# A change to a kernel

A Trainium2 kernel in Tile for eight cores. Each change is traced through the code before it is run; then its result is given, and at the end why.

## The inputs

From the reference program:

~~~python
kernel_name = 'mk_seq_postln_d1_jaxref_r8_99d7b2'
~~~

The reference program's inputs, by name, type and shape, before any split over the cores:

~~~text
L0_attn_x: bfloat16 [32, 256, 128]
L0_attn_qkv_w: bfloat16 [384, 128]
L0_attn_qkv_b: bfloat16 [384]
L0_attn_proj_w: bfloat16 [128, 128]
L0_attn_proj_b: bfloat16 [128]
L0_ffn_ln1_w: bfloat16 [128]
L0_ffn_c_attn_w: bfloat16 [128, 384]
L0_ffn_c_proj_w: bfloat16 [128, 128]
L0_ffn_ln2_w: bfloat16 [128]
L0_ffn_router_w: bfloat16 [128, 8]
L0_ffn_w1: bfloat16 [128, 2048]
L0_ffn_w2: bfloat16 [2048, 128]
~~~

## The kernel

This version passes the check below. Lines that stand in the diff are not repeated here, as marked.

~~~python
import math
import numpy as np
import ml_dtypes
from concourse import mybir
import concourse.bass as bass
BF = mybir.dt.bfloat16
F16 = mybir.dt.float16
F32 = mybir.dt.float32
U32 = mybir.dt.uint32
ALU = mybir.AluOpType
ACTF = mybir.ActivationFunctionType
AX = mybir.AxisListType
NB = 4
SC = 1.0 / math.sqrt(8.0)
EPS = 1e-5
def input_shard_spec():
    return {"L0_attn_x": (("core_a", "core_b", "hbm"), None, None)}
def _consts():
    bf = ml_dtypes.bfloat16
    c = {}
    perm = np.zeros((128, 256), np.float32)
    perm[:, :128] = np.eye(128)
    for i in range(64):
        perm[2 * i + 1, 128 + 2 * i] = -1.0
        perm[2 * i, 128 + 2 * i + 1] = 1.0
    pos = np.arange(256, dtype=np.float64)
    inv = 1.0 / 10000.0 ** (np.arange(0, 8, 2) / 8.0)
    ang = pos[:, None] * inv[None, :]
    cos = np.repeat(np.cos(ang), 2, axis=1)
    sin = np.repeat(np.sin(ang), 2, axis=1)
    cs = np.stack([cos[:, ::1], sin[:, ::1]], 1).reshape(2, 128, 16).transpose(1, 0, 2).reshape(128, 32)
    r = np.arange(128)
    mk = np.zeros((128, 6), np.float32)
    for j in range(2):
        mk[:, j] = (r // 16) % 2 == j
    for j in range(4):
        mk[:, 2 + j] = (r // 8) % 4 == j
    hm = np.zeros((128, 8, 8), np.float32)
    for h in range(8):
        hm[h * 16 : h * 16 + 8, h, :] = 1.0
    iota = np.tile(np.arange(8, dtype=np.float32), (128, 1))
    c["cf"] = np.concatenate([cs, mk, hm.reshape(128, 64), iota], 1).astype(np.float32)
    tri = (r[None, :] >= r[:, None]).astype(np.float32)
    pool = np.zeros((128, 8), np.float32)
    pool[r, r % 8] = 1.0
    ones0 = np.zeros((128, 128), np.float32)
    ones0[0] = 1.0
    c["cb"] = np.concatenate([np.eye(128, dtype=np.float32), perm, ones0], 1).astype(bf)
    c["cb2"] = np.concatenate([np.tile(tri, (1, 4)), pool], 1).astype(bf)
    il = np.zeros((128, 2, 2, 128), np.float16)
    for t in range(2):
        for s in range(2):
            for p in range(128):
                q = 2 * p + s - 128 * t
                if 0 <= q < 128:
                    il[q, t, s, p] = 1.0
    c["ch"] = np.concatenate([np.eye(128, dtype=np.float16), il.reshape(128, 512)], 1)
    return c
def kernel(tc, ins, outs):
    nc = tc.nc
    out = outs[0]
    ins = {k: v[tuple(slice(None) for _ in v.shape)] for k, v in ins.items()}
    x = ins["L0_attn_x"]
    cst = {k: nc.inline_tensor(v, name="c_" + k) for k, v in _consts().items()}
    V, S, G, T, SY = nc.vector, nc.scalar, nc.gpsimd, nc.tensor, nc.sync
# ... lines 66 to 77 stand in the diff
            eng.dma_start(out=t[:], in_=ap)
            return t
        xs = pp.tile([128, 8, 128], BF, name="xs")
        xr = x.rearrange("b (t p) c -> p b t c", p=128)
        xsv = xs[:].rearrange("p (b t) c -> p b t c", t=2)
        SY.dma_start(out=xsv[:, 0], in_=xr[:, 0])
        cb = load("cb", cst["cb"][:, :], [128, 512], BF, S)
        qkvw = cp.tile([128, 3, 128], BF, name="qkvw")
        SY.dma_start(out=qkvw[:], in_=ins["L0_attn_qkv_w"].rearrange("(k p) c -> p k c", p=128))
        braw = cp.tile([1, 512], BF, name="braw")
        qkvb = ins["L0_attn_qkv_b"]
        S.dma_start(out=braw[:, 0:384], in_=qkvb.unsqueeze(0))
        cf = load("cf", cst["cf"][:, :], [128, 110], F32, S)
        ch = load("ch", cst["ch"][:, :], [128, 640], F16)
        cb2 = load("cb2", cst["cb2"][:, :], [128, 520], BF)
        SY.dma_start(out=xsv[:, 1:4], in_=xr[:, 1:4])
        ident, perm, ones0 = cb[:, 0:128], cb[:, 128:384], cb[:, 384:512]
        ident16, ilv = ch[:, 0:128], ch[:, 128:640].rearrange("p (t s q) -> p t s q", t=2, s=2)
        csv, mk, hm, iota8 = cf[:, 0:32].rearrange("p (t k d) -> p t k d", t=2, k=2), cf[:, 32:38], cf[:, 38:102], cf[:, 102:110]
        tri, pool8 = cb2[:, 0:512], cb2[:, 512:520]
        bvcol = cp.tile([128, 1], BF, name="bvcol")
        SY.dma_start(out=bvcol[:], in_=qkvb[256:384].unsqueeze(1))
        pw = cp.tile([128, 128], BF, name="pw")
        SY.dma_start(out=pw[:], in_=ins["L0_attn_proj_w"][:, :])
        pbraw = cp.tile([1, 128], BF, name="pbraw")
        SY.dma_start(out=pbraw[:], in_=ins["L0_attn_proj_b"].unsqueeze(0))
        lnw = cp.tile([128, 2], BF, name="lnw")
        SY.dma_start(out=lnw[:, 0:1], in_=ins["L0_ffn_ln1_w"].unsqueeze(1))
        SY.dma_start(out=lnw[:, 1:2], in_=ins["L0_ffn_ln2_w"].unsqueeze(1))
        caw = cp.tile([128, 384], BF, name="caw")
        SY.dma_start(out=caw[:], in_=ins["L0_ffn_c_attn_w"][:, :])
        cpw = cp.tile([128, 128], BF, name="cpw")
        SY.dma_start(out=cpw[:], in_=ins["L0_ffn_c_proj_w"][:, :])
        rtw = cp.tile([128, 8], BF, name="rtw")
        SY.dma_start(out=rtw[:], in_=ins["L0_ffn_router_w"][:, :])
        w1 = cp.tile([128, 2048], BF, name="w1")
        SY.dma_start(out=w1[:], in_=ins["L0_ffn_w1"][:, :])
        w2 = cp.tile([128, 16, 128], BF, name="w2")
        SY.dma_start(out=w2[:], in_=ins["L0_ffn_w2"].rearrange("(k p) c -> p k c", p=128))
        lnwf = cp.tile([128, 2], F32, name="lnwf")
        mhalf = cp.tile([128, 2], F32, name="mhalf")
        econ = cp.tile([128, 2], F32, name="econ")
        caws = cp.tile([128, 384], F16, name="caws")
        w1s = cp.tile([128, 2048], F16, name="w1s")
        rtws = cp.tile([128, 8], F16, name="rtws")
# ... lines 123 to 398 stand in the diff
                T.matmul(ps[:, k, :], lhsT=caws[:, 128 * k : 128 * k + 128], rhs=xf, start=True, stop=True)
            qk2 = wp.tile([128, 2, 256], F16, name="qk2")
# ... lines 401 to 575 stand in the diff
~~~

## The check

Each version is built for the chip and then run in the instruction-level simulator with its race detector on. The run must end, and the outputs must be finite and agree with the reference within bounds. A version can fail by a data race, a semaphore race, a deadlock, NaN or inf, wrong values, a read of memory that it has not written, or a refusal by the build. The simulator fills memory that was never written with NaN and refuses most reads of bytes that still belong to an earlier tile. Tile gives a tile its slot at its first write; tiles of one tag take their slots in the order in which the code first writes them, while other ready work may be reordered; a deadlock over slots is found when the kernel is built.

## Change 1, to the kernel above

~~~diff
--- before.py
+++ after.py
@@ -66,12 +66,13 @@
     with (
         tc.sbuf_pool(name="const", bufs=1) as cp,
         tc.sbuf_pool(name="pers", bufs=1) as pp,
-        tc.sbuf_pool(name="work", bufs=2) as wp,
+        tc.sbuf_pool(name="work", bufs=3) as wp,
         tc.sbuf_pool(name="ptile", bufs=6) as ptp,
         tc.sbuf_pool(name="hpool", bufs=6) as hp,
         tc.psum_pool(name="psS", bufs=2) as psS,
         tc.psum_pool(name="psA", bufs=1) as psA,
-        tc.psum_pool(name="psM", bufs=3) as psM,
+        tc.psum_pool(name="psM", bufs=2) as psM,
+        tc.psum_pool(name="psZ", bufs=1) as psZ,
     ):
         def load(name, ap, shape, dt, eng=SY):
             t = cp.tile(shape, dt, name=name)
@@ -123,276 +124,301 @@
         sh1 = cp.tile([128, 1], F32, name="sh1")
         sh2 = cp.tile([128, 1], F32, name="sh2")
         brow = cp.tile([128, 512], BF, name="brow")
-        G.memset(brow[:], 0.0)
-        qka, kwa, cna, kq1, kq2, va = [], [], [], [], [], []
-        def setup(i):
-            eng = V if i == 0 else G
-            if i < 2:
-                t = pp.tile([128, 2, 32, 16], F16, name=f"qka{i}")
-                eng.memset(t[:], 0.0)
-                eng.memset(t[:, :, 16:32, 8:9], 1.0)
-                qka.append(t)
-                for lst, nm in ((kwa, "kwa"), (cna, "cna")):
-                    t = pp.tile([128, 2, 16, 16], F16, name=f"{nm}{i}")
-                    G.memset(t[:], 0.0)
-                    lst.append(t)
-            if i < 3:
-                t = pp.tile([128, 2, 4, 256], F16, name=f"kq1{i}")
-                (V if i == 0 else G).memset(t[:], 0.0)
-                kq1.append(t)
-        def setup2(i):
-            t = pp.tile([128, 4, 256], F16, name=f"kq2{i}")
-            G.memset(t[:], 0.0)
-            kq2.append(t)
+        va = []
         for i in range(8):
             t = pp.tile([128, 2, 16, 9], F16, name=f"va{i}")
             va.append(t)
         rl_all = pp.tile([128, 8, 32], F32, name="rl_all")
         xT = pp.tile([128, 8, 128], BF, name="xT")
-        def x_transpose(b):
-            pt = psM.tile([128, 2, 128], BF, name="m")
-            for t in range(2):
-                T.transpose(pt[:, t, :], xs[:, 2 * b + t, :], ident)
-            V.tensor_copy(out=xT[:, 2 * b : 2 * b + 2, :], in_=pt[:])
-        setup(0)
-        V.tensor_copy(out=brow[0:1, 0:256], in_=braw[:, 0:256])
-        V.tensor_scalar(out=brow[0:1, 256:512:2], in0=braw[:, 1:256:2], scalar1=-1.0, scalar2=None, op0=ALU.mult)
-        V.tensor_copy(out=brow[0:1, 257:512:2], in_=braw[:, 0:256:2])
-        x_transpose(0)
         wcat = cp.tile([128, 512], BF, name="wcat")
         wv = cp.tile([128, 128], BF, name="wv")
-        pt = psM.tile([128, 512], F32, name="m")
-        for k in range(2):
-            T.matmul(pt[:, 256 * k : 256 * k + 256], lhsT=qkvw[:, k, :], rhs=perm, start=True, stop=True)
-        for k in range(2):
-            (V.tensor_copy if k == 0 else S.copy)(
-                out=wcat[:].rearrange("p (s k c) -> p k s c", s=2, k=2)[:, k],
-                in_=pt[:].rearrange("p (k s c) -> p k s c", s=2, k=2)[:, k],
-            )
         pwT = cp.tile([128, 128], F16, name="pwT")
         prow = cp.tile([128, 128], F16, name="prow")
-        def prep_wv():
-            pt = psM.tile([128, 128], BF, name="m")
-            T.transpose(pt[:], qkvw[:, 2, :], ident)
-            V.tensor_copy(out=wv[:], in_=pt[:])
-        def prep_late():
-            G.memset(mhalf[:], -0.5)
-            G.memset(econ[:], math.e)
-            G.memset(sh2[:], -20.0)
-            G.memset(prow[:], 0.0)
-            pt = psM.tile([128, 128], BF, name="m")
-            T.transpose(pt[:], pw[:], ident)
-            V.tensor_copy(out=pwT[:], in_=pt[:])
-            pt = psM.tile([1, 128], F32, name="m")
-            T.matmul(pt[:], lhsT=bvcol[:], rhs=pwT[:], start=True, stop=True)
-            V.tensor_tensor(out=prow[0:1, :], in0=pt[:], in1=pbraw[:], op=ALU.add)
-            G.tensor_copy(out=lnwf[:], in_=lnw[:])
-            G.tensor_scalar(out=caws[:], in0=caw[:], scalar1=lnwf[:, 0:1], scalar2=1.0, op0=ALU.mult, op1=ALU.mult)
-        def prep_moe():
-            G.tensor_scalar(out=rtws[:], in0=rtw[:], scalar1=lnwf[:, 1:2], scalar2=1.0, op0=ALU.mult, op1=ALU.mult)
-            for k in range(4):
-                G.tensor_scalar(out=w1s[:, 512 * k : 512 * k + 512], in0=w1[:, 512 * k : 512 * k + 512],
-                                scalar1=lnwf[:, 1:2], scalar2=1.0, op0=ALU.mult, op1=ALU.mult)
-        x1s, xn1T, z2s, xn2T, gates = {}, {}, {}, {}, {}
-        qms, vas = {}, {}
+        qka = [pp.tile([128, 2, 32, 16], F16, name=f"qka{i}") for i in range(2)]
+        kwa = [pp.tile([128, 2, 16, 16], F16, name=f"kwa{i}") for i in range(2)]
+        cna = [pp.tile([128, 2, 16, 16], F16, name=f"cna{i}") for i in range(2)]
+        kq1 = [pp.tile([128, 2, 4, 256], F16, name=f"kq1{i}") for i in range(3)]
+        kq2 = [pp.tile([128, 4, 256], F16, name=f"kq2{i}") for i in range(4)]
+        qms = [pp.tile([128, 2, 2, 256], F16, name=f"qm{i}") for i in range(3)]
+        qm2s = [pp.tile([128, 4, 256], F16, name=f"qm2{i}") for i in range(3)]
+        x1s = [pp.tile([128, 2, 128], F16, name=f"x1{i}") for i in range(4)]
+        xn1T = [pp.tile([128, 2, 128], F16, name=f"xn1T{i}") for i in range(4)]
+        xn2T = [pp.tile([128, 2, 128], F16, name=f"xn2T{i}") for i in range(4)]
+        z2s = [pp.tile([128, 2, 128], F16, name=f"z2{i}") for i in range(4)]
+        gates = [pp.tile([128, 8, 2], F32, name=f"gt{i}") for i in range(4)]
+        fins = [pp.tile([128, 2, 128], BF, name=f"fin{i}") for i in range(4)]
+        everys = [pp.tile([128, 8, 256], BF, name=f"every{i}") for i in range(4)]
+        avs, zps = {}, {}
+        def qka_init(i, eng):
+            eng.memset(qka[i][:], 0.0)
+            eng.memset(qka[i][:, :, 16:32, 8:9], 1.0)
         def rstd(dst, var, n):
             e = wp.tile([128, n], F32, name="rse")
             G.tensor_scalar(out=e[:], in0=var, scalar1=EPS, scalar2=1.0, op0=ALU.add, op1=ALU.mult)
             G.tensor_tensor(out=dst, in0=e[:], in1=mhalf[:, 0:n], op=ALU.pow)
+        def prep_late():
+            G.memset(prow[:], 0.0)
+            G.tensor_copy(out=lnwf[:], in_=lnw[:])
+            pt = psM.tile([128, 128], BF, name="m")
+            T.transpose(pt[:], pw[:], ident)
+            V.tensor_copy(out=pwT[:], in_=pt[:])
+            yield
+            pt = psM.tile([1, 128], F32, name="m")
+            T.matmul(pt[:], lhsT=bvcol[:], rhs=pwT[:], start=True, stop=True)
+            V.tensor_tensor(out=prow[0:1, :], in0=pt[:], in1=pbraw[:], op=ALU.add)
+            G.tensor_scalar(out=caws[:], in0=caw[:], scalar1=lnwf[:, 0:1], scalar2=1.0, op0=ALU.mult, op1=ALU.mult)
+            yield
+        def prep_moe():
+            G.tensor_scalar(out=rtws[:], in0=rtw[:], scalar1=lnwf[:, 1:2], scalar2=1.0, op0=ALU.mult, op1=ALU.mult)
+            for k in range(8):
+                G.tensor_scalar(out=w1s[:, 256 * k : 256 * k + 256], in0=w1[:, 256 * k : 256 * k + 256],
+                                scalar1=lnwf[:, 1:2], scalar2=1.0, op0=ALU.mult, op1=ALU.mult)
+                yield
+        def zero(eng, *aps):
+            for ap in aps:
+                eng.memset(ap, 0.0)
+                yield
         def stageA1(b):
-            pb = b % 2
-            if b > 0:
-                x_transpose(b)
-            qk = qka[pb]
+            qk, kw, cn, kq, vb = qka[b % 2], kwa[b % 2], cna[b % 2], kq1[b % 3], va[b]
             E = V if b == 0 else G
-            kq, vb = kq1[b % 3], va[b]
-            G.memset(vb[:, :, :, 8:9], 1.0)
+            copy = S.copy if b < 2 else V.tensor_copy
+            pt = psM.tile([128, 2, 128], BF, name="m")
+            for t in range(2):
+                T.transpose(pt[:, t, :], xs[:, 2 * b + t, :], ident)
+            V.tensor_copy(out=xT[:, 2 * b : 2 * b + 2, :], in_=pt[:])
+            if b == 0:
+                pt = psM.tile([128, 512], F32, name="m")
+                for k in range(2):
+                    T.matmul(pt[:, 256 * k : 256 * k + 256], lhsT=qkvw[:, k, :], rhs=perm, start=True, stop=True)
+                for k in range(2):
+                    (V.tensor_copy if k == 0 else S.copy)(
+                        out=wcat[:].rearrange("p (s k c) -> p k s c", s=2, k=2)[:, k],
+                        in_=pt[:].rearrange("p (k s c) -> p k s c", s=2, k=2)[:, k],
+                    )
+            yield
             for t in range(2):
                 ps = psM.tile([128, 512], F32, name="m")
                 T.matmul(ps[:], lhsT=xT[:, 2 * b + t, :], rhs=wcat[:], start=True, stop=False)
                 T.matmul(ps[:], lhsT=ones0, rhs=brow[:], start=False, stop=True)
-                t1 = wp.tile([128, 256], F32, name="t1")
-                t2 = wp.tile([128, 256], F32, name="t2")
-                V.tensor_tensor(out=t1[:].rearrange("p (h d) -> p h d", d=8), in0=ps[:, 0:256].rearrange("p (h d) -> p h d", d=8), in1=csv[:, t, 0, :].unsqueeze(1).to_broadcast([128, 32, 8]), op=ALU.mult)
-                V.tensor_tensor(out=t2[:].rearrange("p (h d) -> p h d", d=8), in0=ps[:, 256:512].rearrange("p (h d) -> p h d", d=8), in1=csv[:, t, 1, :].unsqueeze(1).to_broadcast([128, 32, 8]), op=ALU.mult)
-                E.tensor_tensor(
-                    out=qk[:, t, :, 0:8],
-                    in0=t1[:].rearrange("p (h d) -> p h d", d=8),
-                    in1=t2[:].rearrange("p (h d) -> p h d", d=8),
-                    op=ALU.add,
-                )
-            yield
+                t1 = wp.tile([128, 32, 8], F32, name="t1")
+                t2 = wp.tile([128, 32, 8], F32, name="t2")
+                for k, tk in enumerate((t1, t2)):
+                    V.tensor_tensor(
+                        out=tk[:], in0=ps[:, 256 * k : 256 * k + 256].rearrange("p (h d) -> p h d", d=8),
+                        in1=csv[:, t, k, :].unsqueeze(1).to_broadcast([128, 32, 8]), op=ALU.mult)
+                E.tensor_tensor(out=qk[:, t, :, 0:8], in0=t1[:], in1=t2[:], op=ALU.add)
+                if b > 0:
+                    yield
+            if b == 0:
+                pt = psZ.tile([128, 128], BF, name="z")
+                T.transpose(pt[:], qkvw[:, 2, :], ident)
+                S.copy(out=wv[:], in_=pt[:])
+            kk = qk[:, :, 16:32, 0:8]
+            sq = wp.tile([128, 2, 16, 8], F32, name="sq")
+            E.tensor_tensor(out=sq[:], in0=kk, in1=kk, op=ALU.mult)
+            if b > 0:
+                yield
             ps = psM.tile([128, 4, 256], F16, name="m")
             for t in range(2):
                 for k in range(4):
                     T.transpose(
                         ps[:, k, 128 * t : 128 * t + 128],
-                        qk[:, t, 8 * k : 8 * k + 8, :].rearrange("p h e -> p (h e)"),
-                        ident16,
-                    )
+                        qk[:, t, 8 * k : 8 * k + 8, :].rearrange("p h e -> p (h e)"), ident16)
             qkT = wp.tile([128, 4, 256], F16, name="qkT")
-            V.tensor_copy(out=qkT[:], in_=ps[:])
-            yield
-            sq = wp.tile([128, 2, 128], F32, name="sq")
-            kk = qk[:, :, 16:32, 0:8]
-            E.tensor_tensor(out=sq[:].rearrange("p t (h d) -> p t h d", d=8), in0=kk, in1=kk, op=ALU.mult)
+            copy(out=qkT[:], in_=ps[:])
             n1 = wp.tile([128, 32], F32, name="n1")
-            V.tensor_reduce(out=n1[:], in_=sq[:].rearrange("p t (h d) -> p (t h) d", d=8), axis=AX.X, op=ALU.add)
             n2 = wp.tile([128, 32], F32, name="n2")
+            n3 = wp.tile([128, 32], F32, name="n3")
+            V.tensor_reduce(out=n1[:], in_=sq[:].rearrange("p t h d -> p (t h) d"), axis=AX.X, op=ALU.add)
             V.tensor_tensor(out=n2[:], in0=n1[:], in1=n1[:], op=ALU.mult)
-            n3 = wp.tile([128, 32], F32, name="n3")
             V.tensor_scalar(out=n3[:], in0=n2[:], scalar1=40000.0, scalar2=None, op0=ALU.add)
             V.reciprocal(out=n3[:], in_=n3[:])
             V.tensor_tensor(out=n2[:], in0=n2[:], in1=n3[:], op=ALU.mult)
             for t in range(2):
                 E.tensor_tensor(
-                    out=kwa[pb][:, t, :, 0:8],
-                    in0=qk[:, t, 16:32, 0:8],
-                    in1=n2[:, 16 * t : 16 * t + 16].unsqueeze(2).to_broadcast([128, 16, 8]),
-                    op=ALU.mult,
-                )
-            yield
+                    out=kw[:, t, :, 0:8], in0=qk[:, t, 16:32, 0:8],
+                    in1=n2[:, 16 * t : 16 * t + 16].unsqueeze(2).to_broadcast([128, 16, 8]), op=ALU.mult)
+            for g in range(4):
+                (S.copy if b == 0 else G.tensor_copy)(
+                    out=kq[32 * g : 32 * g + 32, :, g, :], in_=qkT[32 * g : 32 * g + 32, 2:4, :])
+            yield
+            if b > 0:
+                yield
             ps = psM.tile([128, 2, 8], F32, name="m")
             for u in range(2):
                 for t in range(2):
-                    T.matmul(
-                        ps[:, u, :],
-                        lhsT=kwa[pb][:, t, 8 * u : 8 * u + 8, :].rearrange("p h e -> p (h e)"),
-                        rhs=pool8, start=(t == 0), stop=(t == 1),
-                    )
+                    T.matmul(ps[:, u, :], lhsT=kw[:, t, 8 * u : 8 * u + 8, :].rearrange("p h e -> p (h e)"),
+                             rhs=pool8, start=(t == 0), stop=(t == 1))
             kg = wp.tile([128, 2, 8, 8], F16, name="kg")
             for u in range(2):
                 V.tensor_tensor(
-                    out=kg[:, u, :, :],
-                    in0=ps[:, u, :].unsqueeze(1).to_broadcast([128, 8, 8]),
-                    in1=hm.rearrange("p (h g) -> p h g", g=8),
-                    op=ALU.mult,
-                )
-            for g in range(4):
-                E.tensor_copy(out=kq[32 * g : 32 * g + 32, :, g, :], in_=qkT[32 * g : 32 * g + 32, 2:4, :])
-            yield
+                    out=kg[:, u, :, :], in0=ps[:, u, :].unsqueeze(1).to_broadcast([128, 8, 8]),
+                    in1=hm.rearrange("p (h g) -> p h g", g=8), op=ALU.mult)
+            if b > 0:
+                yield
             ps = psM.tile([128, 2, 2, 64], F32, name="m")
             for t in range(2):
                 for u in range(2):
-                    T.matmul(
-                        ps[:, t, u, :], lhsT=qkT[:, u, 128 * t : 128 * t + 128],
-                        rhs=kg[:, u, :, :].rearrange("p h g -> p (h g)"), start=True, stop=True,
-                    )
+                    T.matmul(ps[:, t, u, :], lhsT=qkT[:, u, 128 * t : 128 * t + 128],
+                             rhs=kg[:, u, :, :].rearrange("p h g -> p (h g)"), start=True, stop=True)
             V.tensor_reduce(
-                out=cna[pb][:, :, :, 8],
-                in_=ps[:].rearrange("p t u (h g) -> p t (u h) g", g=8),
-                axis=AX.X, op=ALU.max, negate=True,
-            )
-            yield
-            ps = psM.tile([128, 2, 128], F32, name="m")
-            for t in range(2):
-                T.matmul(ps[:, t, :], lhsT=xT[:, 2 * b + t, :], rhs=wv[:], start=True, stop=True)
-            V.tensor_copy(out=vb[:, :, :, 0:8], in_=ps[:].rearrange("p t (h d) -> p t h d", d=8))
-            yield
+                out=cn[:, :, :, 8], in_=ps[:].rearrange("p t u (h g) -> p t (u h) g", g=8),
+                axis=AX.X, op=ALU.max, negate=True)
+            if b > 0:
+                yield
             ps = psM.tile([128, 2, 256], F16, name="m")
             for t in range(2):
                 for u in range(2):
-                    T.transpose(
-                        ps[:, u, 128 * t : 128 * t + 128],
-                        cna[pb][:, t, 8 * u : 8 * u + 8, :].rearrange("p h e -> p (h e)"),
-                        ident16,
-                    )
+                    T.transpose(ps[:, u, 128 * t : 128 * t + 128],
+                                cn[:, t, 8 * u : 8 * u + 8, :].rearrange("p h e -> p (h e)"), ident16)
             qc = wp.tile([128, 2, 256], F16, name="qc")
             V.tensor_tensor(out=qc[:], in0=ps[:], in1=qkT[:, 0:2, :], op=ALU.add)
-            qm = wp.tile([128, 2, 2, 256], F16, name="qm")
             for j in range(2):
-                V.tensor_scalar(out=qm[:, :, j, :], in0=qc[:], scalar1=mk[:, j : j + 1], scalar2=None, op0=ALU.mult)
-            qms[b] = qm
-        def stageB1(b):
-            pb = b % 2
-            av = psA.tile([128, 2, 16, 9], F32, name="av")
-            avs[b] = av
-            qm = qms[b]
-            for u in range(2):
-                for g in range(4):
-                    s = psS.tile([128, 2, 512], F32, name="s")
-                    for kb in range(2):
-                        T.matmul(
-                            s[:, kb, :], lhsT=kq1[b % 3][:, u, g, 128 * kb : 128 * kb + 128],
-                            rhs=qm[:, u, :, :].rearrange("p j q -> p (j q)"), start=True, stop=True,
-                        )
-                    p = ptp.tile([128, 2, 2, 256], BF, name="p")
-                    S.activation(
-                        out=p[:].rearrange("p k j q -> p (k j q)"), in_=s[:].rearrange("p k q -> p (k q)"),
-                        func=ACTF.Exp, bias=sh1[:, 0:1], scale=SC,
-                    )
-                    for j in range(2):
-                        h = 8 * u + 2 * g + j
-                        for qb in range(2):
-                            for kb in range(2):
-                                T.matmul(
-                                    av[:, qb, h, :], lhsT=p[:, kb, j, 128 * qb : 128 * qb + 128],
-                                    rhs=va[b][:, kb, h, :], start=(kb == 0), stop=(kb == 1),
-                                )
-                    yield
-        def attn_norm(av, slot):
+                V.tensor_scalar(out=qms[b % 3][:, :, j, :], in0=qc[:], scalar1=mk[:, j : j + 1], scalar2=None, op0=ALU.mult)
+            ps = psM.tile([128, 2, 128], F32, name="m")
+            for t in range(2):
+                T.matmul(ps[:, t, :], lhsT=xT[:, 2 * b + t, :], rhs=wv[:], start=True, stop=True)
+            copy(out=vb[:, :, :, 0:8], in_=ps[:].rearrange("p t (h d) -> p t h d", d=8))
+            yield
+        def newav(b):
+            avs[b] = psA.tile([128, 2, 16, 9], F32, name="av")
+        def iterB1(b, i):
+            u, g = i // 4, i % 4
+            s = psS.tile([128, 2, 512], F32, name="s")
+            for kb in range(2):
+                T.matmul(s[:, kb, :], lhsT=kq1[b % 3][:, u, g, 128 * kb : 128 * kb + 128],
+                         rhs=qms[b % 3][:, u, :, :].rearrange("p j q -> p (j q)"), start=True, stop=True)
+            p = ptp.tile([128, 2, 2, 256], BF, name="p")
+            S.activation(out=p[:].rearrange("p k j q -> p (k j q)"), in_=s[:].rearrange("p k q -> p (k q)"),
+                         func=ACTF.Exp, bias=sh1[:, 0:1], scale=SC)
+            def later():
+                if i == 0:
+                    newav(b)
+                av = avs[b]
+                for j in range(2):
+                    h = 8 * u + 2 * g + j
+                    for qb in range(2):
+                        for kb in range(2):
+                            T.matmul(av[:, qb, h, :], lhsT=p[:, kb, j, 128 * qb : 128 * qb + 128],
+                                     rhs=va[b][:, kb, h, :], start=(kb == 0), stop=(kb == 1))
+            return later
+        def iterB2(b, i):
+            g, jp = i // 2, i % 2
+            vv, kq = va[4 + b], kq2[b]
+            s = psS.tile([128, 1024], F32, name="s")
+            q2 = qm2s[b % 3][:, 2 * jp : 2 * jp + 2, :]
+            T.matmul(s[:, 0:512].rearrange("p (t j q) -> p t j q", t=2, j=2), lhsT=kq[:, g, 0:128],
+                     rhs=q2.rearrange("p j (t q) -> p t j q", t=2), start=True, stop=True)
+            T.matmul(s[:, 512:768].rearrange("p (j q) -> p j q", j=2), lhsT=kq[:, g, 128:256],
+                     rhs=q2[:, :, 128:256], start=True, stop=True)
+            p = ptp.tile([128, 3, 2, 128], BF, name="p")
+            S.activation(out=p[:].rearrange("p a j q -> p (a j q)"), in_=s[:, 0:768], func=ACTF.Exp, bias=sh2[:, 0:1], scale=SC)
+            if jp == 0:
+                V.tensor_tensor(
+                    out=p[:, 0:3:2, :, :].rearrange("p a j q -> p a (j q)"),
+                    in0=p[:, 0:3:2, :, :].rearrange("p a j q -> p a (j q)"),
+                    in1=tri.rearrange("p (a f) -> p a f", a=2), op=ALU.mult)
+            else:
+                for a in (0, 2):
+                    G.affine_select(
+                        out=p[:, a, :, :], in_=p[:, a, :, :], pattern=[[0, 2], [1, 128]],
+                        compare_op=ALU.is_ge, fill=0.0, base=0, channel_multiplier=-1)
+            def later():
+                if i == 0:
+                    newav(4 + b)
+                av = avs[4 + b]
+                for j in range(2):
+                    h = 4 * g + 2 * jp + j
+                    T.matmul(av[:, 0, h, :], lhsT=p[:, 0, j, :], rhs=vv[:, 0, h, :], start=True, stop=True)
+                    T.matmul(av[:, 1, h, :], lhsT=p[:, 1, j, :], rhs=vv[:, 0, h, :], start=True, stop=False)
+                    T.matmul(av[:, 1, h, :], lhsT=p[:, 2, j, :], rhs=vv[:, 1, h, :], start=False, stop=True)
+            return later
+        def iterD(b, q):
+            xf = xn2T[b][:].rearrange("p t q -> p (t q)")
+            s = psS.tile([128, 4, 256], F32, name="s")
+            for f in range(4):
+                T.matmul(s[:, f, :], lhsT=w1s[:, 128 * (4 * q + f) : 128 * (4 * q + f) + 128], rhs=xf, start=True, stop=True)
+            h = hp.tile([128, 4, 256], F16, name="h")
+            S.activation(out=h[:].rearrange("p f q -> p (f q)"), in_=s[:].rearrange("p f q -> p (f q)"), func=ACTF.Gelu)
+            pr = hp.tile([128, 2, 2, 128], F16, name="pr")
+            def later():
+                ps = psM.tile([128, 2, 2, 128], F32, name="m")
+                for e in range(2):
+                    for t in range(2):
+                        for f in range(2):
+                            T.matmul(ps[:, e, t, :], lhsT=h[:, 2 * e + f, t:256:2],
+                                     rhs=w2[:, 4 * q + 2 * e + f, :], start=(f == 0), stop=(f == 1))
+                V.tensor_tensor(out=pr[:], in0=ps[:],
+                                in1=gates[b][:, 2 * q : 2 * q + 2, :].unsqueeze(3).to_broadcast([128, 2, 2, 128]), op=ALU.mult)
+            def last():
+                if q == 0:
+                    z = psZ.tile([128, 2, 128], F32, name="z") if b % 2 == 0 else psA.tile([128, 2, 128], F32, name="av")
+                    zps[b] = z
+                    for s2 in range(2):
+                        for t in range(2):
+                            T.matmul(z[:, s2, :], lhsT=ilv[:, t, s2, :], rhs=z2s[b][:, t, :], start=(t == 0 and s2 == 0), stop=False)
+                z = zps[b]
+                for e in range(2):
+                    T.matmul(z[:].rearrange("p t c -> p (t c)"), lhsT=ident16, rhs=pr[:, e].rearrange("p t c -> p (t c)"),
+                             start=False, stop=(q == 3 and e == 1))
+            return later, last
+        def attn_norm(av, slot, yT):
             rl = rl_all[:, slot, :].rearrange("p (t h) -> p t h", t=2)
             V.reciprocal(out=rl, in_=av[:, :, :, 8])
             y = wp.tile([128, 2, 128], F16, name="y")
-            for t in range(2):
-                V.tensor_tensor(
-                    out=y[:, t, :].rearrange("p (h d) -> p h d", d=8), in0=av[:, t, :, 0:8],
-                    in1=rl[:, t, :].unsqueeze(2).to_broadcast([128, 16, 8]), op=ALU.mult,
-                )
+            V.tensor_tensor(
+                out=y[:].rearrange("p t (h d) -> p (t h) d", d=8),
+                in0=av[:].rearrange("p t h d -> p (t h) d")[:, :, 0:8],
+                in1=rl_all[:, slot, :].unsqueeze(2).to_broadcast([128, 32, 8]), op=ALU.mult)
+            yield
             ps = psM.tile([128, 2, 128], F16, name="m")
             for t in range(2):
                 T.transpose(ps[:, t, :], y[:, t, :], ident16)
-            yT = wp.tile([128, 2, 128], F16, name="yT")
             V.tensor_copy(out=yT[:], in_=ps[:])
-            return yT
+            yield
         def stats(src):
             st = wp.tile([128, 2, 6], F32, name="st")
             mv = wp.tile([128, 2, 2], F32, name="mv")
             for t in range(2):
                 V.bn_stats(out=st[:, t, :], in_=src[:, t, :])
+            for t in range(2):
                 V.bn_aggr(out=mv[:, t, :], in_=st[:, t, :])
             r = wp.tile([128, 2], F32, name="r")
             rstd(r[:], mv[:, :, 1], 2)
             return mv, r
-        def norm(dst, src, mv, r, eng=None):
-            for t in range(2):
-                (eng or V).tensor_scalar(
-                    out=dst[:, t, :], in0=src[:, t, :], scalar1=mv[:, t, 0:1], scalar2=r[:, t : t + 1],
-                    op0=ALU.subtract, op1=ALU.mult,
-                )
+        def norm(dst, src, mv, r):
+            for t in range(2):
+                V.tensor_scalar(out=dst[:, t, :], in0=src[:, t, :], scalar1=mv[:, t, 0:1], scalar2=r[:, t : t + 1],
+                                op0=ALU.subtract, op1=ALU.mult)
         def stageC1(b):
-            yT = attn_norm(avs[b], 2 * b)
-            yield
-            z = psM.tile([128, 2, 128], F32, name="m")
+            yT = wp.tile([128, 2, 128], F16, name="yT")
+            yield from attn_norm(avs[b], 2 * b, yT)
+            z = psZ.tile([128, 2, 128], F32, name="z")
             for t in range(2):
                 T.matmul(z[:, t, :], lhsT=yT[:, t, :], rhs=pwT[:], start=True, stop=False)
                 T.matmul(z[:, t, :], lhsT=ident, rhs=xs[:, 2 * b + t, :], start=False, stop=False)
                 T.matmul(z[:, t, :], lhsT=ones0, rhs=prow[:], start=False, stop=True)
             mv, r = stats(z)
-            x1 = wp.tile([128, 2, 128], F16, name="x1", bufs=4)
-            norm(x1, z, mv, r)
-            x1s[b] = x1
-            yield
             v2 = wp.tile([128, 2], F32, name="v2")
             G.tensor_tensor(out=v2[:], in0=r[:], in1=r[:], op=ALU.mult)
             G.tensor_tensor(out=v2[:], in0=v2[:], in1=mv[:, :, 1], op=ALU.mult)
             r2 = wp.tile([128, 2], F32, name="r2")
             rstd(r2[:], v2[:], 2)
+            yield
+            yield
+            x1 = x1s[b]
+            norm(x1, z, mv, r)
             xn = wp.tile([128, 2, 128], F16, name="xn")
-            for t in range(2):
-                G.tensor_scalar(out=xn[:, t, :], in0=x1[:, t, :], scalar1=r2[:, t : t + 1], scalar2=1.0, op0=ALU.mult, op1=ALU.mult)
+            yield
+            for t in range(2):
+                V.tensor_scalar(out=xn[:, t, :], in0=x1[:, t, :], scalar1=r2[:, t : t + 1], scalar2=None, op0=ALU.mult)
+            yield
             ps = psM.tile([128, 2, 128], F16, name="m")
             for t in range(2):
                 T.transpose(ps[:, t, :], xn[:, t, :], ident16)
-            xt = wp.tile([128, 2, 128], F16, name="xn1T")
+            xt = xn1T[b]
             V.tensor_copy(out=xt[:], in_=ps[:])
-            xn1T[b] = xt
-        qm2s = {}
-        def stageA2(b):
-            pb = b % 2
-            xt = xn1T[b]
-            setup2(b)
-            G.memset(va[4 + b][:, :, :, 8:9], 1.0)
+            yield
             xf = xt[:].rearrange("p t q -> p (t q)")
             ps = psM.tile([128, 2, 256], F32, name="m")
             for k in range(2):
@@ -401,175 +427,139 @@
             V.tensor_copy(out=qk2[:], in_=ps[:])
             for g in range(4):
                 G.tensor_copy(out=kq2[b][32 * g : 32 * g + 32, g, :], in_=qk2[32 * g : 32 * g + 32, 1, :])
-            qm2 = wp.tile([128, 4, 256], F16, name="qm2")
             for j in range(4):
-                V.tensor_scalar(out=qm2[:, j, :], in0=qk2[:, 0, :], scalar1=mk[:, 2 + j : 3 + j], scalar2=None, op0=ALU.mult)
-            qm2s[b] = qm2
+                V.tensor_scalar(out=qm2s[b % 3][:, j, :], in0=qk2[:, 0, :], scalar1=mk[:, 2 + j : 3 + j], scalar2=None, op0=ALU.mult)
             yield
             ps = psM.tile([128, 2, 128], F32, name="m")
             for t in range(2):
                 T.matmul(ps[:, t, :], lhsT=xt[:, t, :], rhs=caws[:, 256:384], start=True, stop=True)
             V.tensor_copy(out=va[4 + b][:, :, :, 0:8], in_=ps[:].rearrange("p t (h d) -> p t h d", d=8))
-        def stageB2(b):
-            pb = b % 2
-            av = psA.tile([128, 2, 16, 9], F32, name="av")
-            avs[b] = av
-            qm = qm2s[b]
-            vv = va[4 + b]
-            for g in range(4):
-                for jp in range(2):
-                    s = psS.tile([128, 1024], F32, name="s")
-                    k0 = kq2[b][:, g, 0:128]
-                    k1 = kq2[b][:, g, 128:256]
-                    q2 = qm[:, 2 * jp : 2 * jp + 2, :]
-                    T.matmul(s[:, 0:512].rearrange("p (t j q) -> p t j q", t=2, j=2), lhsT=k0,
-                             rhs=q2.rearrange("p j (t q) -> p t j q", t=2), start=True, stop=True)
-                    T.matmul(s[:, 512:768].rearrange("p (j q) -> p j q", j=2), lhsT=k1,
-                             rhs=q2[:, :, 128:256], start=True, stop=True)
-                    p = ptp.tile([128, 3, 2, 128], BF, name="p")
-                    S.activation(out=p[:].rearrange("p a j q -> p (a j q)"), in_=s[:, 0:768], func=ACTF.Exp, bias=sh2[:, 0:1], scale=SC)
-                    if jp == 0:
-                        V.tensor_tensor(
-                            out=p[:, 0:3:2, :, :].rearrange("p a j q -> p a (j q)"),
-                            in0=p[:, 0:3:2, :, :].rearrange("p a j q -> p a (j q)"),
-                            in1=tri.rearrange("p (a f) -> p a f", a=2), op=ALU.mult)
-                    else:
-                        for a in (0, 2):
-                            G.affine_select(
-                                out=p[:, a, :, :], in_=p[:, a, :, :], pattern=[[0, 2], [1, 128]],
-                                compare_op=ALU.is_ge, fill=0.0, base=0, channel_multiplier=-1)
-                    for j in range(2):
-                        h = 4 * g + 2 * jp + j
-                        T.matmul(av[:, 0, h, :], lhsT=p[:, 0, j, :], rhs=vv[:, 0, h, :], start=True, stop=True)
-                        T.matmul(av[:, 1, h, :], lhsT=p[:, 1, j, :], rhs=vv[:, 0, h, :], start=True, stop=False)
-                        T.matmul(av[:, 1, h, :], lhsT=p[:, 2, j, :], rhs=vv[:, 1, h, :], start=False, stop=True)
-                    yield
+            yield
         def stageC2(b):
-            yT = attn_norm(avs[b], 2 * b + 1)
-            yield
-            z = psM.tile([128, 2, 128], F32, name="m")
+            yT = wp.tile([128, 2, 128], F16, name="yT")
+            yield from attn_norm(avs[4 + b], 2 * b + 1, yT)
+            z = psZ.tile([128, 2, 128], F32, name="z")
             for t in range(2):
                 T.matmul(z[:, t, :], lhsT=yT[:, t, :], rhs=cpw[:], start=True, stop=False)
                 T.matmul(z[:, t, :], lhsT=ident16, rhs=x1s[b][:, t, :], start=False, stop=True)
             mv, r = stats(z)
-            z2 = wp.tile([128, 2, 128], F16, name="z2", bufs=4)
-            V.tensor_tensor(out=z2[:], in0=z[:], in1=x1s[b][:], op=ALU.add)
-            z2s[b] = z2
+            V.tensor_tensor(out=z2s[b][:], in0=z[:], in1=x1s[b][:], op=ALU.add)
+            yield
             yield
             xn = wp.tile([128, 2, 128], F16, name="xn")
             norm(xn, z, mv, r)
+            yield
             ps = psM.tile([128, 2, 128], F16, name="m")
             for t in range(2):
                 T.transpose(ps[:, t, :], xn[:, t, :], ident16)
-            xt = wp.tile([128, 2, 128], F16, name="xn2T", bufs=4)
+            xt = xn2T[b]
             V.tensor_copy(out=xt[:], in_=ps[:])
-            xn2T[b] = xt
+            yield
             ps = psM.tile([128, 2, 8], F32, name="m")
             for t in range(2):
                 T.matmul(ps[:, t, :], lhsT=xt[:].rearrange("p t q -> p (t q)")[:, t:256:2], rhs=rtws[:], start=True, stop=True)
-            yield
             lg = wp.tile([128, 2, 8], F32, name="lg")
             V.tensor_copy(out=lg[:], in_=ps[:])
             mx = wp.tile([128, 2, 8], F32, name="mx")
             ix = wp.tile([128, 2, 8], U32, name="ix")
             for t in range(2):
                 V.max(out=mx[:, t, :], in_=lg[:, t, :])
+            d = wp.tile([128, 2], F32, name="gd")
+            V.tensor_tensor(out=d[:], in0=mx[:, :, 1], in1=mx[:, :, 0], op=ALU.subtract)
+            e2 = wp.tile([128, 2], F32, name="ge")
+            G.tensor_tensor(out=e2[:], in0=econ[:], in1=d[:], op=ALU.pow)
+            for t in range(2):
                 V.max_index(out=ix[:, t, :], in_max=mx[:, t, :], in_values=lg[:, t, :])
             ixf = wp.tile([128, 2, 2], F32, name="ixf")
             V.tensor_copy(out=ixf[:], in_=ix[:, :, 0:2])
-            d = wp.tile([128, 2], F32, name="gd")
-            V.tensor_tensor(out=d[:], in0=mx[:, :, 1], in1=mx[:, :, 0], op=ALU.subtract)
+            yield
             g = wp.tile([128, 2, 2], F32, name="gg")
-            e2 = wp.tile([128, 2], F32, name="ge")
-            G.tensor_tensor(out=e2[:], in0=econ[:], in1=d[:], op=ALU.pow)
             g1 = wp.tile([128, 2], F32, name="g1")
             V.tensor_scalar(out=g1[:], in0=e2[:], scalar1=1.0, scalar2=None, op0=ALU.add)
             V.reciprocal(out=g[:, :, 0], in_=g1[:])
             V.tensor_tensor(out=g[:, :, 1], in0=e2[:], in1=g[:, :, 0], op=ALU.mult)
-            gt = wp.tile([128, 8, 2], F32, name="gt", bufs=4)
+            gt = gates[b]
             gb = wp.tile([128, 8, 2], F32, name="gb")
             for t in range(2):
                 G.tensor_scalar(out=gt[:, :, t], in0=iota8, scalar1=ixf[:, t, 0:1], scalar2=g[:, t, 0:1], op0=ALU.is_equal, op1=ALU.mult)
                 G.tensor_scalar(out=gb[:, :, t], in0=iota8, scalar1=ixf[:, t, 1:2], scalar2=g[:, t, 1:2], op0=ALU.is_equal, op1=ALU.mult)
             G.tensor_tensor(out=gt[:], in0=gt[:], in1=gb[:], op=ALU.add)
-            gates[b] = gt
-        fins, everys = {}, {}
-        def stageD(b):
-            xf = xn2T[b][:].rearrange("p t q -> p (t q)")
-            gt = gates[b]
-            z = psA.tile([128, 2, 128], F32, name="av")
-            for s2 in range(2):
-                for t in range(2):
-                    T.matmul(z[:, s2, :], lhsT=ilv[:, t, s2, :], rhs=z2s[b][:, t, :], start=(t == 0 and s2 == 0), stop=False)
-            for q in range(4):
-                s = psS.tile([128, 4, 256], F32, name="s")
-                for f in range(4):
-                    T.matmul(s[:, f, :], lhsT=w1s[:, 128 * (4 * q + f) : 128 * (4 * q + f) + 128], rhs=xf, start=True, stop=True)
-                h = hp.tile([128, 4, 256], F16, name="h")
-                S.activation(out=h[:].rearrange("p f q -> p (f q)"), in_=s[:].rearrange("p f q -> p (f q)"), func=ACTF.Gelu)
-                ps = psM.tile([128, 2, 2, 128], F32, name="m")
-                for e in range(2):
-                    for t in range(2):
-                        for f in range(2):
-                            T.matmul(ps[:, e, t, :], lhsT=h[:, 2 * e + f, t:256:2],
-                                     rhs=w2[:, 4 * q + 2 * e + f, :], start=(f == 0), stop=(f == 1))
-                pr = hp.tile([128, 2, 2, 128], F16, name="pr")
-                V.tensor_tensor(out=pr[:], in0=ps[:],
-                                in1=gt[:, 2 * q : 2 * q + 2, :].unsqueeze(3).to_broadcast([128, 2, 2, 128]), op=ALU.mult)
-                for e in range(2):
-                    T.matmul(z[:].rearrange("p t c -> p (t c)"), lhsT=ident16, rhs=pr[:, e].rearrange("p t c -> p (t c)"),
-                             start=False, stop=(q == 3 and e == 1))
-                yield
-            fins[b] = z
+            yield
         def stageE(b):
-            z = fins[b]
-            mv, r = stats(z)
-            fin = pp.tile([128, 2, 128], BF, name=f"fin{b}")
-            norm(fin, z, mv, r)
-            yield
-            every = pp.tile([128, 8, 256], BF, name=f"every{b}")
+            mv, r = stats(zps[b])
+            yield
+            yield
+            norm(fins[b], zps[b], mv, r)
+            yield
+            send(b)
+            yield
+        def send(b):
+            every, fin = everys[b], fins[b]
             with tc.collective(replica_groups=[list(range(8))], shared_outs=[every[:]], sems=1) as cc:
                 (recv,) = cc.sems
                 cc.remote_dma_broadcast_einops(
                     every[:], fin[:].rearrange("p t c -> p (t c)"), remote_sem=recv, repeat="R p f -> S p R f")
                 cc.wait_inc(recv, 16, acquire=[every[:]])
+        def store(b):
             ov = out[:, :, :].rearrange("(r b) (p t) c -> b p r (t c)", b=NB, t=2)
-            SY.dma_start(out=ov[b, :, 0:4], in_=every[:, 0:4])
-            S.dma_start(out=ov[b, :, 4:8], in_=every[:, 4:8])
-        G.memset(sh1[:], -25.0)
-        avs = {}
-        def fn(f, *a):
-            f(*a)
-            return
-            yield
-        def drive(main, *bg):
-            import itertools
-            bgs = [list_pieces for list_pieces in bg]
-            chain = itertools.chain(*bgs)
-            more = True
-            for _ in main:
-                for _k in range(2):
-                    if more:
-                        try:
-                            next(chain)
-                        except StopIteration:
-                            more = False
-            for _ in chain:
-                pass
-        setup(1)
-        drive(stageA1(0), fn(prep_wv), stageA1(1))
-        setup(2)
-        drive(stageB1(0), stageA1(2), fn(prep_late))
-        drive(stageB1(1), stageC1(0), stageA1(3), fn(prep_moe))
-        drive(stageB1(2), stageC1(1), stageA2(0))
-        drive(stageB1(3), stageC1(2), stageA2(1))
-        drive(stageB2(0), stageC1(3), stageA2(2))
-        drive(stageB2(1), stageC2(0), stageA2(3))
-        drive(stageB2(2), stageC2(1))
-        drive(stageB2(3), stageC2(2))
-        drive(stageD(0), stageC2(3))
-        drive(stageD(1), stageE(0))
-        drive(stageD(2), stageE(1))
-        drive(stageD(3), stageE(2))
-        for _ in stageE(3):
-            pass
+            SY.dma_start(out=ov[b, :, 0:4], in_=everys[b][:, 0:4])
+            SY.dma_start(out=ov[b, :, 4:8], in_=everys[b][:, 4:8])
+        ET = mybir.EngineType
+        with tc.manual_schedule(engines={ET.PE, ET.Activation, ET.DVE, ET.Pool}):
+            G.memset(brow[:], 0.0)
+            qka_init(0, V)
+            G.memset(kwa[0][:], 0.0)
+            G.memset(cna[0][:], 0.0)
+            V.memset(kq1[0][:], 0.0)
+            G.memset(sh1[:], -25.0)
+            G.memset(sh2[:], -20.0)
+            G.memset(mhalf[:], -0.5)
+            G.memset(econ[:], math.e)
+            for i in range(4):
+                G.memset(va[i][:, :, :, 8:9], 1.0)
+            S.copy(out=brow[0:1, 0:256], in_=braw[:, 0:256])
+            S.mul(out=brow[0:1, 256:512:2], in_=braw[:, 1:256:2], mul=-1.0)
+            S.copy(out=brow[0:1, 257:512:2], in_=braw[:, 0:256:2])
+            qka_init(1, G)
+            G.memset(kwa[1][:], 0.0)
+            G.memset(cna[1][:], 0.0)
+            a0, a1 = stageA1(0), stageA1(1)
+            next(a0)
+            next(a0)
+            G.memset(kq1[1][:], 0.0)
+            for _ in a0:
+                next(a1, None)
+            stream = [("B1", b, i) for b in range(4) for i in range(8)]
+            stream += [("B2", b, i) for b in range(4) for i in range(8)]
+            stream += [("D", b, i) for b in range(4) for i in range(4)]
+            starts = {0: [a1, zero(G, kq1[2][:]), prep_late()], 1: [stageA1(2)], 6: [prep_moe()], 9: [stageA1(3)],
+                      14: [zero(G, *(kq2[i][:] for i in range(4)))]}
+            for b in range(4):
+                starts.setdefault(8 * b + 10, []).append(stageC1(b))
+                starts.setdefault(42 + 8 * b, []).append(stageC2(b))
+                starts.setdefault(64 + 4 * b + 7, []).append(stageE(b))
+            for i in range(4, 8):
+                G.memset(va[i][:, :, :, 8:9], 1.0)
+            due, active = {}, []
+            it = 0
+            while it < len(stream) or active or any(k >= it for k in due) or any(k >= it for k in starts):
+                if it < len(stream):
+                    kind, b, i = stream[it]
+                    if kind == "D":
+                        l1, l2 = iterD(b, i)
+                        due.setdefault(it + 2, []).append(l1)
+                        due.setdefault(it + 3, []).append(l2)
+                    else:
+                        l = (iterB1 if kind == "B1" else iterB2)(b, i)
+                        due.setdefault(it + (3 if i == 0 else 2), []).append(l)
+                for f in due.pop(it, []):
+                    f()
+                active += starts.pop(it, [])
+                for g in list(active):
+                    try:
+                        next(g)
+                    except StopIteration:
+                        active.remove(g)
+                it += 1
+        for b in range(NB):
+            store(b)
~~~

### Trace

1. The diff, hunk by hunk.
 - Pools: `work` goes from 2 to 3 bufs; `psM` goes from 3 to 2; `psZ` with one buf is new.
 - Setup: per-stage lists become fixed `pp` tiles (`qka`, `kwa`, `cna`, `kq1`, `kq2`, `qms`, `qm2s`, `x1s`, `xn1T`, `xn2T`, `z2s`, `gates`, `fins`, `everys`); their memsets move.
 - `stageA1`: same arithmetic, cut into pieces; `wv` goes through `psZ` tag `z`.
 - `iterB1`, `iterB2`, `iterD`: each returns delayed closures; `psA` tag `av`, and `z` for D on `psZ` or `psA`.
 - `stageC1`, `stageC2`, `stageE`: z moves from `psM` to `psZ`; A2 is merged into C1.
 - Driver: `drive` becomes one counted loop inside `tc.manual_schedule` over PE, Activation, DVE and Pool. Stores go after it.

2. PSUM space. `psS` has two tiles of 4 KiB, so 4 banks. `av` is 2*16*9*4 = 1152 B, so 1 bank. `psM` has 2 banks and `psZ` has 1. The sum is 8, equal to the 8 banks the Trainium skill's PSUM page gives per partition. It fits exactly, and `psZ` holds one live tile.

3. SBUF space. The `work` tiles sum to roughly 10 KiB, so about 30 KiB at three bufs; `pers` is near 76 KiB, with `everys` 16, `kq1` 12 and `kq2` 8; `ptile` is 12, `hpool` 18, `const` about 25. That is near 160 KiB against some 208 usable, far from the limit.

4. Are the new persistent tiles written before they are read? `qka_init(0, V)` and the memsets of `kwa[0]`, `cna[0]` and `kq1[0]` precede `stageA1(0)`. `qka_init(1, G)` and its partners precede `stageA1(1)`, and `kq1[1]` is cleared before a1 is first advanced. `zero(G, kq1[2][:])` runs at trip 0, before `stageA1(2)` at trip 1 reaches its copy. The `kq2` clears run at trips 14 to 17; C1(0) starts at 10 and writes `kq2[0]` in its eighth piece, at trip 17. `kq2[0]` is cleared at 14. Ones in `va[4..7]` are set before the loop. These close.

5. Are reused slots such as `qms[b % 3]` overwritten too early? `stageA1(3)` starts at trip 9 and writes `qms[0]` and `kq1[0]`; B1(0) issued its last reads at trip 7. C1(3) starts at 34 and writes `qm2s[0]` at 41; B2(0) reads it at trips 32 to 39. The earlier readers come first in the code, so the tracked write-after-read holds.

6. The `av` slot. For B1 block b, `due.setdefault(it + (3 if i == 0 else 2), ...)` puts the i=0 closure at 8b+3 and the last one at 8b+9. C1(b) starts at 8b+10, and its first piece makes both reads of `av`. `newav(b+1)` runs at 8b+11. For b=3 the reads fall at 34 and `newav(4)` at 35. For the last B2 block the closure falls at 65 and C2(3) reads at 66. Each old tile is finished, in code order, before the next is first written. No cycle here.

7. `psM` with two slots: every piece fills a tile and drains it with V or S before its `yield`, `later` in D included. No tile spans a yield, so two slots suffice.

8. The `psZ` slot in the attention part. C1(b) runs `attn_norm` in two pieces, at 8b+10 and 8b+11, then writes z at 8b+12. After `stats` come two yields, and `norm(x1, z, mv, r)` is the last read, at 8b+14. For b=3 that is 36 to 38. C2(b) starts at 42+8b, writes z at 44+8b and reads it last in `norm(xn, z, mv, r)` at 46+8b: 44 to 46, 52 to 54, 60 to 62, and for b=3, 68 to 70. These spans do not overlap.

9. Does D's z meet one of these spans? `stream` has 32 B1 and 32 B2 entries, so D(0,0) is at trip 64. `due.setdefault(it + 3, []).append(l2)` puts its `last` at 67. There q == 0 and `b % 2 == 0`, so `z = psZ.tile([128, 2, 128], F32, name="z")` is first written at 67. Its remaining accumulations run at 68, 69 and 70 (q = 1, 2, 3). `stageE(0)` starts at 64+7 = 71: `stats` at 71, an empty piece at 72, and `norm(fins[b], zps[b], mv, r)`, the last read, at 73. The tile holds the only `psZ` slot from 67 to 73.

10. C2(3) writes its own z at 68, inside that span. In trip 68 the `due` closures run first, giving D(0)'s q=1 matmuls, and then the active generators, giving C2(3)'s z matmul into tag `z`. That matmul needs D(0)'s z released, which needs the DVE reads of trips 71 and 73. Those need the q=2 and q=3 matmuls of trips 69 and 70, which stand behind the blocked matmul on PE.

11. Can anything break the ring? PE is listed in `tc.manual_schedule(engines={ET.PE, ...})`, so its stream follows the written order. The Trainium skill's TensorE page says only LDWEIGHTS is pulled ahead and matmuls stay in program order. With reordering, D(0) could have finished first, since it needs only `gates[0]` and `xn2T[0]`; the manual order removes that route. The DVE side is stuck as well: E(0)'s reads stand behind C2(3)'s `stats`, which waits for the blocked matmul.

12. The remaining D tiles, briefly. D(1) on `av` starts at 71 after reads at 66; D(2) on `psZ` at 75 after 73; D(3) on `av` at 79 after E(1)'s norm at 77. Only D(0) against C2(3) crosses.

13. Weighing: operands, space and first writes close. The slot cycle on `psZ` at trips 67 to 73 depends on no timing and is visible when slots are assigned. The forecast is a deadlock found at the build.

Verdict before the run: it deadlocks (chance of passing: 4 in 100).

### Result

The version deadlocked.

~~~text
concourse.bass_interp.DeadlockException: Deadlock detected!
Tile z_1900 (needed by I-1901, InstMatmult from kernel.py::443) is waiting for a slot of tag 'z' (without tag= or offset=, a tile's tag is its name) of pool 'psZ' (bufs=1); all of that tag's slots are held by z_1859.
If the tiles on a line above must be live at the same time, raise bufs= for their tag or give some of them another tag.
Core 0, ins I-1902, InstMatmult from kernel.py::444 deadlocked waiting for instruction I-1901, InstMatmult from kernel.py::443 to start in instruction I-1902
Core 0, ins I-1903, InstMatmult from kernel.py::443 deadlocked waiting for instruction I-1902, InstMatmult from kernel.py::444 to start in instruction I-1903
Core 0, ins I-1904, InstMatmult from kernel.py::444 deadlocked waiting for instruction I-1903, InstMatmult from kernel.py::443 to start in instruction I-1904
Core 0, ins I-1904, InstMatmult from kernel.py::444 deadlocked waiting for instruction I-1902, InstMatmult from kernel.py::444 to start in instruction I-1904
Core 0, ins I-1907, InstBNStats from kernel.py::383 deadlocked waiting for instruction I-1902, InstMatmult from kernel.py::444 to complete in instruction I-1907
Core 0, ins I-1907, InstBNStats from kernel.py::383 deadlocked waiting for instruction I-1904, InstMatmult from kernel.py::444 to complete in instruction I-1907
Core 0, ins I-1908, InstBNStats from kernel.py::383 deadlocked waiting for instruction I-1907, InstBNStats from kernel.py::383 to start in instruction I-1908
Core 0, ins I-1909, InstBNStatsAggregate from kernel.py::385 deadlocked waiting for instruction I-1907, InstBNStats from kernel.py::383 to complete in instruction I-1909
Core 0, ins I-1909, InstBNStatsAggregate from kernel.py::385 deadlocked waiting for instruction I-1908, Ins
~~~

## Trying a fix

Steps 9 and 10 found it: z_1900, the C2(3) tile behind I-1901, waits for z_1859, D(0)'s tile, in `psZ` (bufs=1). A repair must separate their lifetimes; all eight banks are used, so `iterD`'s parity is swapped. The message is cut.

~~~diff
--- before.py
+++ after.py
@@ -353,5 +353,5 @@
             def last():
                 if q == 0:
-                    z = psZ.tile([128, 2, 128], F32, name="z") if b % 2 == 0 else psA.tile([128, 2, 128], F32, name="av")
+                    z = psZ.tile([128, 2, 128], F32, name="z") if b % 2 == 1 else psA.tile([128, 2, 128], F32, name="av")
                     zps[b] = z
                     for s2 in range(2):
~~~

`av` is last read by C2(3) at trip 66; D(0) takes it from 67 to 73 and D(2) from 75 to 81. C2(3) holds `z` from 68 to 70, then D(1) from 71 to 77 and D(3) from 79 to 85. No spans cross, and the bank total stays eight. The remaining risk is a second fault hidden by the deadlock, such as one around the collective sends inside the manual schedule. Chance of passing: 85 in 100.

The patched version passed the check.

The run confirms that the build no longer deadlocks and that the whole check passes; the patched version was not run on a chip. The patch cures the fault: it swaps the pools of D's four z tiles, so only slots and the waits for them change, and every matmul keeps its trip. The lifetimes of D(0)'s and C2(3)'s tiles still overlap, 67 to 73 and 68 to 70, but now in different slots; "must separate their lifetimes" was too strict. It gives up no part of the change. Another place, not run, would be `stageC2`: for b=3 alone its z could take `av`, free from trip 66 until D(1) needs it at 71.

## Why change 1 failed

The rule is one of lifetimes: under a fixed engine order, a tile that needs a one-buffer slot must be first written after the last use of the tile before it, in written order, if that use needs work that stands behind the first write, and the message shows the slot still held. Before the change, C2's z stood in `psM` with three buffers and D's z in `psA`, so the two never shared a tag. No `tc.manual_schedule` fixed the order of PE and DVE either.

On a chip. The build stops while the instructions are being ordered, so no program exists and nothing reaches a chip.

The trace in hindsight. The forecast was right. Steps 9 and 10 decided it, and both hold.

Step 1 is false for one stage: "`stageC1`, `stageC2`, `stageE`: z moves from `psM` to `psZ`". `stageE` allocates no z; D's z stood on `psA` before and now goes to `psZ` or `psA`.

Step 11 is false in "it needs only `gates[0]` and `xn2T[0]`". D(0) also reads `z2s[0]`, `w1s`, `w2` and `ilv`. That `tc.manual_schedule` keeps the written order was read from its name, a guess. The result agrees with it: I-1902 waits for I-1901 to start.

The patched version has the same pools and passed, so the tiles do fit.

To carry over. When a change fixes the engine order by hand and moves tiles of several stages onto a one-buffer tag, write down each tile's first write and last read in driver trips, and check that no other first write of that tag falls between them.
